# A change to a kernel

A Trainium2 kernel in Tile for eight cores. Each change is traced through the code before it is run; then its result is given, and at the end why.

## The inputs

From the reference program:

~~~python
kernel_name = 'mk_adj_resnorm_d1_adj_r2_fb550d'
_drawn_inputs = setup_float32
def setup_float32(seed: int=0):
    np.random.seed(seed)
    _w = jnp.asarray
    def _rec_inputs():
        import jax
        import jax.numpy as jnp
        _gk = jax.random.key(0)
        x = 7.22e-05 + 1 * jax.random.normal(jax.random.fold_in(_gk, 1), (2048, 512), jnp.float32)
        _w = (1.0 + jnp.arange(2048, dtype=jnp.float32)) ** (-0.5)
        _w = _w / _w.mean()
        _pij = jnp.clip(0.000976562 * _w[:, None] * _w[None, :], 0.0, 1.0)
        _a = jax.random.uniform(jax.random.fold_in(_gk, 2), (2048, 2048)) < _pij
        _a = jnp.logical_or(_a, jnp.swapaxes(_a, -1, -2))
        _a = jnp.logical_or(_a, jnp.eye(2048, dtype=bool))
        _af = _a.astype(jnp.float32)
        _d = jnp.maximum(_af.sum(-1), 1.0) ** (-0.5)
        _af = _af * _d[..., :, None] * _d[..., None, :]
        adj = _af
        return (x, adj)
    x, adj = _rec_inputs()
    def _L0_gnn_setup():
        import jax, jax.numpy as jnp
        import numpy as np
        N = 4096
        D = 512
        def adjacent_mat(adj):
            adj = adj + jnp.eye(adj.shape[0], dtype=adj.dtype)
            deg = jnp.sum(adj, axis=1)
            dinv = jnp.where(deg > 0, deg ** (-0.5), 0.0).astype(adj.dtype)
            return dinv[:, None] * adj * dinv[None, :]
        key = jax.random.key(0)
        k1, k2 = jax.random.split(key)
        x = jax.random.normal(k1, (N, D), dtype=jnp.float32)
        Coefficient2 = 1e-08 * jnp.ones((N, N), dtype=jnp.float32)
        A = jax.random.uniform(k2, (N, N), dtype=jnp.float32)
        return {'x': x, 'Coefficient2': Coefficient2, 'A': A}
    _L0_gnn_all = _L0_gnn_setup()
    _L0_gnn_in = {k: v for k, v in _L0_gnn_all.items() if k in ()}
    del _L0_gnn_all
    return {'x': x, 'adj': adj}
def setup_float32(seed=0):
    import zlib
    import numpy as np
    out = dict(_drawn_inputs(seed))
    spreads = {}
    factors = {}
    for name, (base, spread) in spreads.items():
        noise = np.random.default_rng([zlib.crc32(name.encode()), seed]).standard_normal(out[name].shape)
        drawn = base * np.exp(spread * noise) if base else spread * noise
        out[name] = jnp.asarray(drawn.astype(out[name].dtype))
    for name, factor in factors.items():
        out[name] = (out[name] * factor).astype(out[name].dtype)
    return out
def setup_inputs():
    return {k: jnp.asarray(v).astype(jnp.bfloat16) for k, v in setup_float32(0).items()}
~~~

## The kernel

This version passes the check below.

~~~python
import concourse.bass as bass
import concourse.tile as tile
from concourse import libnrt, mybir
from concourse.masks import make_identity
BF = mybir.dt.bfloat16
F32 = mybir.dt.float32
ALU = mybir.AluOpType
ACTF = mybir.ActivationFunctionType
AX = mybir.AxisListType
ET = mybir.EngineType
N, D, R, P, M = 2048, 512, 256, 128, 2
H = D // 2
G = [list(range(8))]
SYNC = mybir.DependencyInfo(mybir.DependencyClass.Sync, mybir.DependencyReason.DATA)
def input_shard_spec():
    return {"adj": (("core_a", "core_b", "hbm"), None)}
def kernel(tc, ins, outs):
    nc = tc.nc
    x, adj, out = ins["x"], ins["adj"], outs[0]
    with (
        tc.sbuf_pool(name="sbuf", bufs=1) as sb,
        tc.psum_pool(name="pst", bufs=4) as pst,
        tc.psum_pool(name="ps", bufs=1) as ps,
    ):
        T = lambda shape, dt, name: sb.tile(shape, dt, name=name)
        xp = [[T([P, 8, H], BF, f"x{h}{m}") for m in range(M)] for h in range(2)]
        ar = [T([P, N], BF, f"ar{m}") for m in range(M)]
        ac = [T([P, 8, R], BF, f"ac{m}") for m in range(M)]
        at = [T([P, 8, R], BF, f"at{m}") for m in range(M)]
        s = [T([P, 8, R], BF, f"s{m}") for m in range(M)]
        sd = [[T([P, R], BF, f"sd{m}{r}") for r in range(8)] for m in range(M)]
        NP = 26
        part = T([P, NP], F32, "part")
        pall = T([P, 8, NP], F32, "pall")
        w = [[T([P, H], BF, f"w{m}{h}") for h in range(2)] for m in range(M)]
        wall = [[T([P, 8, H], BF, f"wall{m}{h}") for h in range(2)] for m in range(M)]
        oa = T([P, D], BF, "oa")
        oalla = T([P, 8, D], BF, "oalla")
        ob = [T([P, H], BF, f"ob{b}") for b in range(2)]
        oallb = T([P, 8, D], BF, "oallb")
        xv = x[:, :].rearrange("(r m p) d -> m p r d", p=P, m=M)
        shared = [pall[:]] + [a[:] for a in ac] + [wall[m][h][:] for m in range(M) for h in range(2)]
        shared += [oalla[:]] + [oallb[:]]
        with (
            tc.collective(replica_groups=G, shared_outs=shared, sems=12) as cc,
            tc.manual_schedule(engines={ET.PE, ET.DVE, ET.Activation, ET.SP, ET.Pool}),
        ):
            def gather(dst, src, i):
                inc = cc.remote_dma_broadcast_einops(dst, src, remote_sem=cc.sems[i], repeat="R p f -> S p R f")
                cc.wait_inc(cc.sems[i], inc, acquire=[dst])
            def swap(m):
                inc = cc.remote_dma_broadcast_einops(
                    ac[m][:],
                    ar[m][:].rearrange("p (s f) -> p s f", s=8),
                    remote_sem=cc.sems[5 + m],
                    rearrange="R p S f -> S p R f",
                )
                trig = cc.triggers[-1]
                cc.wait_inc(cc.sems[5 + m], inc, acquire=[ac[m][:]])
                return trig
            def loadx(h, m, r0, r1):
                return nc.sync.dma_start(out=xp[h][m][:, r0:r1, :], in_=xv[m][:, r0:r1, h * H : (h + 1) * H])
            def after(inst, dep):
                tc.add_manual_dep(inst.ins, dep.ins.name, SYNC, reason="order of the DMA queue")
            PIECES = [(0, 0, 1024), (0, 1024, 2048), (1, 0, 1024), (1, 1024, 1536), (1, 1536, 2048)]
            for m, c0, c1 in PIECES:
                nc.sync.dma_start(out=ar[m][:, c0:c1], in_=adj[m * P : (m + 1) * P, c0:c1])
            dz = T([P, 512], BF, "dz")
            nc.vector.memset(dz[:], 0.0)
            ones = T([P, 1], BF, "ones")
            nc.vector.memset(ones[:], 1.0)
            eps = T([P, 1], F32, "eps")
            nc.vector.memset(eps[:], 1e-5)
            warm = T([P, 1], F32, "warm")
            nc.scalar.activation(warm[:], eps[:], ACTF.Sqrt)
            ident = T([P, P], BF, "ident")
            make_identity(nc, ident[:])
            z = [[None, None], [None, None]]
            z[0] = [ps.tile([P, 512], F32, name=f"z0{m}", tag=f"z0{m}") for m in range(M)]
            dps = ps.tile([P, 512], F32, name="dps", tag="dps")
            def dummy(n, cols=512):
                for _ in range(n):
                    nc.tensor.matmul(dps[:, 0:cols], dz[:, 0:P], dz[:, 0:cols], start=True, stop=True)
            cp = ps.tile([P, M, 16], F32, name="cp", tag="cp")
            junk = T([P, 1024], BF, "junk")
            pts = [[pst.tile([P, 4, R], BF, name="pt", tag="pt") for hf in range(2)] for m in range(M)]
            def colsum(m, k0, k1):
                for k in range(k0, k1):
                    nc.tensor.matmul(
                        cp[:, m, k : k + 1], ar[m][:, k * P : (k + 1) * P], ones[:], start=True, stop=True
                    )
            def transp(m, k0, k1, par):
                for k in range(k0, k1):
                    if k % 2 in par:
                        nc.tensor.transpose(
                            pts[k % 2][k // 8][:, k // 2 % 4, m * P : (m + 1) * P],
                            ar[m][:, k * P : (k + 1) * P],
                            ident[:],
                        )
            def rowsum(m, c0, mid, c1, j):
                i = min(j, 1)
                if c1 > mid:
                    nc.scalar.activation(
                        junk[:, 0 : c1 - mid], ar[m][:, mid:c1], ACTF.Copy, accum_out=part[:, 19 + 5 * m + i : 20 + 5 * m + i]
                    )
                half = (mid - c0) // 2
                jv = T([P, half], F32, f"jv{m}{j}")
                return nc.vector.scalar_tensor_tensor(
                    jv[:],
                    ar[m][:, c0 : c0 + half],
                    0.0,
                    ar[m][:, c0 + half : mid],
                    ALU.add,
                    ALU.add,
                    accum_out=part[:, 16 + 5 * m + j : 17 + 5 * m + j],
                )
            nc.vector.memset(part[:], 0.0)
            pid_a = nc.scalar.partition_id()
            pid_p = nc.gpsimd.partition_id()
            colsum(0, 0, 8)
            transp(0, 0, 8, (0, 1))
            rowsum(0, 0, 512, 1024, 0)
            colsum(0, 8, 16)
            transp(0, 8, 16, (0, 1))
            rowsum(0, 1024, 1536, 2048, 1)
            g0 = nc.vector.tensor_copy(part[:, 0:16], cp[:, 0, :])
            colsum(1, 0, 8)
            rowsum(1, 0, 640, 1024, 0)
            colsum(1, 8, 12)
            g1 = rowsum(1, 1024, 1536, 1536, 1)
            colsum(1, 12, 16)
            rowsum(1, 1536, 1920, 2048, 2)
            nc.vector.tensor_tensor(part[:, 0:16], part[:, 0:16], cp[:, 1, :], ALU.add)
            transp(1, 0, 16, (0,))
            transp(1, 0, 16, (1,))
            swap(0)
            gather(pall[:], part[:], 0)
            after(loadx(0, 0, 0, 3), g0)
            after(loadx(0, 0, 3, 8), g1)
            dummy(2)
            cpd = ps.tile([P, 512], F32, name="cpd", tag="cp")
            nc.tensor.matmul(cpd[:], dz[:, 0:P], dz[:], start=True, stop=True)
            def add(m, r0, r1):
                q = slice(r0, r1)
                a = pts[m][0][:, q, :] if r1 <= 4 else at[m][:, q, :]
                eng = nc.gpsimd if (m, r0) in ((0, 6), (1, 4)) else nc.vector
                return eng.tensor_tensor(s[m][:, q, :], a, ac[m][:, q, :], ALU.add)
            def copy_at(m, r0, r1):
                nc.scalar.copy(at[m][:, r0:r1, :], pts[m][r0 // 4][:, r0 % 4 : r0 % 4 + r1 - r0, :])
            ga = add(0, 0, 4)
            after(swap(1), ga)
            for q in [(0, 1, 0, 2), (0, 1, 2, 5), (0, 1, 5, 8), (1, 0, 0, 4), (1, 0, 4, 8), (1, 1, 0, 4), (1, 1, 4, 8)]:
                l = loadx(*q)
                if q == (0, 1, 0, 2):
                    after(l, ga)
            copy_at(0, 4, 8)
            add(0, 6, 8)
            csum = T([P, 16], F32, "csum")
            rsum = T([P, 8, M], F32, "rsum")
            deg = T([P, 16], F32, "deg")
            msk = T([P, 16], mybir.dt.uint32, "msk")
            sq = T([P, 16], F32, "sq")
            dinv = T([P, 8, M], F32, "dinv")
            nc.vector.memset(dinv[:], 0.0)
            nc.vector.reduce_sum(csum[:], pall[:, :, 0:16].rearrange("p r k -> p k r"), AX.X)
            nc.vector.reduce_sum(rsum[:], pall[:, :, 16:26].rearrange("p r (m c) -> p r m c", m=M), AX.X)
            nc.vector.scalar_tensor_tensor(
                deg[:], csum[:], 2.0, rsum[:].rearrange("p r m -> p (r m)"), ALU.add, ALU.add
            )
            nc.scalar.activation(sq[:], deg[:], ACTF.Sqrt)
            nc.vector.tensor_single_scalar(msk[:], deg[:], 0.0, ALU.is_gt)
            add(0, 4, 5)
            nc.vector.reciprocal(sq[:], sq[:])
            nc.vector.copy_predicated(dinv[:].rearrange("p r m -> p (r m)"), msk[:], sq[:])
            copy_at(1, 4, 8)
            dmy = T([P, M], F32, "dmy")
            c2 = T([P, M], F32, "c2")
            V, A = nc.vector, nc.scalar
            nc.gpsimd.tensor_copy(dmy[:], dinv[:, bass.ds(pid_p, 1), :].rearrange("p o m -> p (o m)"))
            nc.gpsimd.tensor_tensor(c2[:], dmy[:], dmy[:], ALU.mult)
            nc.gpsimd.tensor_scalar_mul(c2[:], c2[:], 2.0)
            add(1, 4, 6)
            v = [[T([P, H], F32, f"v{m}{h}") for h in range(2)] for m in range(M)]
            def own(m, h):
                nc.gpsimd.tensor_scalar_mul(
                    v[m][h][:], xp[h][m][:, bass.ds(pid_p, 1), :].rearrange("p o f -> p (o f)"), c2[:, m : m + 1]
                )
            def scale(eng, m, r):
                d = dinv[:, r, m : m + 1]
                if eng is nc.scalar:
                    nc.scalar.mul(sd[m][r][:], s[m][:, r, :], d)
                else:
                    nc.vector.tensor_scalar_mul(sd[m][r][:], s[m][:, r, :], d)
            scale(V, 0, 0)
            scale(V, 0, 1)
            scale(A, 0, 2)
            scale(V, 0, 3)
            scale(A, 0, 4)
            add(0, 5, 6)
            scale(V, 0, 7)
            scale(V, 0, 5)
            scale(A, 0, 6)
            add(1, 0, 2)
            add(1, 2, 4)
            scale(V, 1, 0)
            scale(A, 1, 1)
            scale(V, 1, 2)
            scale(A, 1, 3)
            scale(V, 1, 4)
            scale(A, 1, 5)
            add(1, 6, 8)
            scale(V, 1, 6)
            scale(A, 1, 7)
            copy_at(0, 0, 4)
            copy_at(1, 0, 4)
            own(0, 0)
            own(1, 0)
            def mm1(z, m, h, mm, r0):
                for r in range(r0, r0 + 4):
                    nc.tensor.matmul(
                        z[:, 0:H],
                        sd[mm][r][:, m * P : (m + 1) * P],
                        xp[h][mm][:, r, :],
                        start=(mm == 0 and r == 0),
                        stop=(mm == 1 and r == 7),
                    )
            def evac(z, m, h):
                nc.vector.scalar_tensor_tensor(
                    w[m][h][:], z[:, 0:H], dmy[:, m : m + 1], v[m][h][:], ALU.mult, ALU.add
                )
                gather(wall[m][h][:], w[m][h][:], 1 + 2 * h + m)
            for mm in range(M):
                for r in range(8):
                    for m in range(M):
                        nc.tensor.matmul(
                            z[0][m][:, 0:H],
                            sd[mm][r][:, m * P : (m + 1) * P],
                            xp[0][mm][:, r, :],
                            start=(mm == 0 and r == 0),
                            stop=(mm == 1 and r == 7),
                        )
            for m in range(M):
                evac(z[0][m], m, 0)
            for m in range(M):
                own(m, 1)
            z[1] = [pst.tile([P, 512], F32, name=f"z1{m}", tag="pt") for m in range(M)]
            for m, i in ((0, 0), (1, 0), (0, 1), (1, 1), (0, 2), (0, 3), (1, 2), (1, 3)):
                mm1(z[1][m], m, 1, i // 2, i % 2 * 4)
                if i == 3:
                    evac(z[1][m], m, 1)
            for m in range(M):
                for h in range(2):
                    nc.gpsimd.memset(w[m][h][:, 0:1], 0.0)
            xown = lambda h, m: xp[h][m][:, bass.ds(pid_a, 1), :].rearrange("p o f -> p (o f)")
            C = 128
            spare = [z[1][0][:, 0:C], z[1][1][:, 0:C], pst.tile([P, C], F32, name="spare", tag="pt")[:]]
            ya = [[dps[:, 0:H]], [cpd[:, 0:C], spare[0]]]
            yb = [[ps.tile([P, C], F32, name=f"yb{b}", tag=f"z0{b}")[:], spare[1 + b]] for b in range(2)]
            KS = [(mm, r) for mm in range(M) for r in range(8)]
            def finish(st, tag, meanwhile=lambda mv: None):
                mv = T([P, 2], F32, f"mv{tag}")
                sd_ = T([P, 1], F32, f"std{tag}")
                rs = T([P, 1], F32, f"rs{tag}")
                nc.vector.bn_aggr(mv[:], st[:])
                nc.scalar.activation(sd_[:], mv[:, 1:2], ACTF.Sqrt, bias=eps[:])
                meanwhile(mv)
                nc.vector.reciprocal(rs[:], sd_[:])
                return mv, rs
            nc.scalar.copy(ya[0][0], xown(0, 0))
            for c in range(2):
                nc.scalar.copy(ya[1][c], xown(1, 0)[:, c * C : (c + 1) * C])
            def fill_b(b, c):
                for h in range(2):
                    nc.scalar.copy(
                        yb[b][c][h * 64 : h * 64 + 64, :], xown(h, 1)[b * 64 : b * 64 + 64, c * C : (c + 1) * C]
                    )
            for b, c in ((0, 0), (1, 0), (0, 1)):
                fill_b(b, c)
            def tile_b(b, c, ks):
                for i in ks:
                    mm, r = KS[i]
                    for h in range(2):
                        nc.tensor.matmul(
                            yb[b][c][h * 64 : h * 64 + 64, :],
                            at[mm][:, r, P + b * 64 : P + b * 64 + 64],
                            wall[mm][h][:, r, c * C : (c + 1) * C],
                            start=False,
                            stop=(i == 15),
                            skip_group_check=True,
                            tile_position=(0, 64 * h),
                        )
            def tile_a(h, c, ks):
                cols = slice(0, H) if h == 0 else slice(c * C, (c + 1) * C)
                for i in ks:
                    mm, r = KS[i]
                    step = P if (h, i) < (1, 8) else 64
                    for p in range(0, P, step):
                        nc.tensor.matmul(
                            ya[h][c][p : p + step, :],
                            at[mm][:, r, p : p + step],
                            wall[mm][h][:, r, cols],
                            start=False,
                            stop=(i == 15),
                            skip_group_check=True,
                            **({"tile_position": (0, p)} if step < P else {}),
                        )
            EARLY = 1
            sta = T([P, 4, 6], F32, "sta")
            tile_a(0, 0, range(16))
            for c in range(2):
                nc.vector.bn_stats(sta[:, c, :], ya[0][0][:, c * C : (c + 1) * C])
            for c in range(2):
                tile_a(1, c, range(8))
            nc.tensor.matmul(yb[1][1], dz[:, 0:P], dz[:, 0:C], start=True, stop=True)
            fill_b(1, 1)
            tile_b(0, 0, range(EARLY))
            for c in range(2):
                tile_a(1, c, range(8, 16))
                nc.vector.bn_stats(sta[:, 2 + c, :], ya[1][c])
            yca = T([P, H], F32, "yca")
            mv, rs = finish(
                sta, "a", lambda mv: nc.vector.tensor_scalar(yca[:], ya[0][0], mv[:, 0:1], None, ALU.subtract)
            )
            nc.scalar.mul(oa[:, 0:H], yca[:], rs[:])
            for c in range(2):
                nc.vector.tensor_scalar(
                    oa[:, H + c * C : H + (c + 1) * C], ya[1][c], mv[:, 0:1], rs[:], ALU.subtract, ALU.mult
                )
            nc.scalar.dma_start(out=out[0:P, :], in_=oa[:])
            for b in range(2):
                stb = T([P, 4, 6], F32, f"stb{b}")
                for c in range(2):
                    tile_b(b, c, range(EARLY if (b, c) == (0, 0) else 0, 16))
                    nc.vector.bn_stats(stb[:, c, :], yb[b][c])
                nc.vector.tensor_copy(stb[0:64, 2:4, :], stb[64:128, 0:2, :])
                nc.vector.tensor_copy(stb[64:128, 2:4, :], stb[0:64, 0:2, :])
                yc = T([P, C], F32, f"yc{b}")
                mv, rs = finish(
                    stb,
                    f"b{b}",
                    lambda mv: nc.vector.tensor_scalar(yc[:], yb[b][0], mv[:, 0:1], None, ALU.subtract),
                )
                nc.scalar.mul(ob[b][:, 0:C], yc[:], rs[:])
                nc.vector.tensor_scalar(ob[b][:, C:H], yb[b][1], mv[:, 0:1], rs[:], ALU.subtract, ALU.mult)
            ov = out[:, :].rearrange("(r q) d -> q r d", r=8)
            SEM = [7, 8, 9, 10, 11, 0, 5, 6]
            steps = []
            for h in range(2):
                q = slice(h * H, (h + 1) * H)
                steps.append((ov[0:P, :, q], oalla[:, :, q], [(oalla[:, :, q], oa[:, q])]))
            for b in range(2):
                q = slice(b * 64, b * 64 + 64)
                parts = [(oallb[q, :, h * H : (h + 1) * H], ob[b][h * 64 : h * 64 + 64, :]) for h in range(2)]
                steps.append((ov[P + b * 64 : P + b * 64 + 64], oallb[q], parts))
            for arm in tc.SwitchCoreId([ET.Pool, ET.SP]):
                base = arm.logical - arm.logical % 8
                ph = lambda r: libnrt.logical_to_physical_core_id(base + r, arm.node_id_4)
                mask = lambda r: libnrt.get_dma_mask_from_physical(ph(r), ph(0))
                near = [r for r in range(1, 8) if bin(mask(r)).count("1") == 16]
                far = [r for r in range(1, 8) if r not in near]
                dst = libnrt.PhysicalAddress.from_phys(ph(0), arm.node_id_4)
                r = arm.logical - base
                for i, (_, _, parts) in enumerate(steps if r else []):
                    for every, own in parts:
                        cc.remote_dma(
                            every[:, r, :],
                            own,
                            remote_sem=cc.sems[SEM[2 * i + (r in far)]],
                            pid=dst.pnc,
                            routing_id=dst.rid,
                            dma_engine_mask=mask(r),
                        )
                if r == 0:
                    for i, (view, every, parts) in enumerate(steps):
                        if i >= 2:
                            for h, (_, own) in enumerate(parts):
                                q = P + 64 * (i - 2)
                                nc.gpsimd.dma_start(out=out[q : q + 64, h * H : (h + 1) * H], in_=own)
                        for g, grp in enumerate((near, far)):
                            total = len(parts) * sum(bin(mask(r)).count("1") for r in grp)
                            cc.wait_inc(cc.sems[SEM[2 * i + g]], total, acquire=[every[:, r, :] for r in grp])
                            todo = list(grp)
                            while todo:
                                r0 = r1 = todo.pop(0)
                                while todo and todo[0] == r1 + 1:
                                    r1 = todo.pop(0)
                                nc.sync.dma_start(out=view[:, r0 : r1 + 1, :], in_=every[:, r0 : r1 + 1, :])
~~~

## The check

Each version is built for the chip and then run in the instruction-level simulator with its race detector on. The run must end, and the outputs must be finite and agree with the reference within bounds. A version can fail by a data race, a semaphore race, a deadlock, NaN or inf, wrong values, a read of memory that it has not written, or a refusal by the build. The simulator fills memory that was never written with NaN and refuses most reads of bytes that still belong to an earlier tile. Tile gives a tile its slot at its first write; tiles of one tag take their slots in the order in which the code first writes them, while other ready work may be reordered; a deadlock over slots is found when the kernel is built.

## Change 1, to the kernel above

~~~diff
--- before.py
+++ after.py
@@ -69,10 +69,6 @@
             nc.vector.memset(dz[:], 0.0)
             ones = T([P, 1], BF, "ones")
             nc.vector.memset(ones[:], 1.0)
-            eps = T([P, 1], F32, "eps")
-            nc.vector.memset(eps[:], 1e-5)
-            warm = T([P, 1], F32, "warm")
-            nc.scalar.activation(warm[:], eps[:], ACTF.Sqrt)
             ident = T([P, P], BF, "ident")
             make_identity(nc, ident[:])
             z = [[None, None], [None, None]]
@@ -167,10 +163,8 @@
             nc.vector.scalar_tensor_tensor(
                 deg[:], csum[:], 2.0, rsum[:].rearrange("p r m -> p (r m)"), ALU.add, ALU.add
             )
-            nc.scalar.activation(sq[:], deg[:], ACTF.Sqrt)
+            nc.gpsimd.tensor_single_scalar(sq[:], deg[:], -0.5, ALU.pow)
             nc.vector.tensor_single_scalar(msk[:], deg[:], 0.0, ALU.is_gt)
-            add(0, 4, 5)
-            nc.vector.reciprocal(sq[:], sq[:])
             nc.vector.copy_predicated(dinv[:].rearrange("p r m -> p (r m)"), msk[:], sq[:])
             copy_at(1, 4, 8)
             dmy = T([P, M], F32, "dmy")
@@ -193,6 +187,7 @@
                     nc.vector.tensor_scalar_mul(sd[m][r][:], s[m][:, r, :], d)
             scale(V, 0, 0)
             scale(V, 0, 1)
+            add(0, 4, 5)
             scale(A, 0, 2)
             scale(V, 0, 3)
             scale(A, 0, 4)
@@ -253,19 +248,22 @@
                     nc.gpsimd.memset(w[m][h][:, 0:1], 0.0)
             xown = lambda h, m: xp[h][m][:, bass.ds(pid_a, 1), :].rearrange("p o f -> p (o f)")
             C = 128
-            spare = [z[1][0][:, 0:C], z[1][1][:, 0:C], pst.tile([P, C], F32, name="spare", tag="pt")[:]]
+            spare = [z[1][0][:, 0:C], z[1][1][:, 0:C], ps.tile([P, C], F32, name="spare", tag="dps")[:]]
             ya = [[dps[:, 0:H]], [cpd[:, 0:C], spare[0]]]
             yb = [[ps.tile([P, C], F32, name=f"yb{b}", tag=f"z0{b}")[:], spare[1 + b]] for b in range(2)]
             KS = [(mm, r) for mm in range(M) for r in range(8)]
-            def finish(st, tag, meanwhile=lambda mv: None):
+            def finish(st, tag):
                 mv = T([P, 2], F32, f"mv{tag}")
-                sd_ = T([P, 1], F32, f"std{tag}")
                 rs = T([P, 1], F32, f"rs{tag}")
+                nb = T([P, 1], F32, f"nb{tag}")
                 nc.vector.bn_aggr(mv[:], st[:])
-                nc.scalar.activation(sd_[:], mv[:, 1:2], ACTF.Sqrt, bias=eps[:])
-                meanwhile(mv)
-                nc.vector.reciprocal(rs[:], sd_[:])
-                return mv, rs
+                nc.gpsimd.tensor_scalar(rs[:], mv[:, 1:2], 1e-5, -0.5, ALU.add, ALU.pow)
+                nc.vector.scalar_tensor_tensor(nb[:], mv[:, 0:1], -1.0, rs[:], ALU.mult, ALU.mult)
+                return mv, rs, nb
+            def norm_v(dst, src, mv, rs, nb):
+                nc.vector.tensor_scalar(dst, src, mv[:, 0:1], rs[:], ALU.subtract, ALU.mult)
+            def norm_a(dst, src, mv, rs, nb):
+                nc.scalar.activation(dst, src, ACTF.Identity, bias=nb[:], scale=rs[:])
             nc.scalar.copy(ya[0][0], xown(0, 0))
             for c in range(2):
                 nc.scalar.copy(ya[1][c], xown(1, 0)[:, c * C : (c + 1) * C])
@@ -304,29 +302,23 @@
                             skip_group_check=True,
                             **({"tile_position": (0, p)} if step < P else {}),
                         )
-            EARLY = 1
+            EARLY = 2
             sta = T([P, 4, 6], F32, "sta")
             tile_a(0, 0, range(16))
             for c in range(2):
                 nc.vector.bn_stats(sta[:, c, :], ya[0][0][:, c * C : (c + 1) * C])
             for c in range(2):
                 tile_a(1, c, range(8))
-            nc.tensor.matmul(yb[1][1], dz[:, 0:P], dz[:, 0:C], start=True, stop=True)
-            fill_b(1, 1)
             tile_b(0, 0, range(EARLY))
             for c in range(2):
                 tile_a(1, c, range(8, 16))
                 nc.vector.bn_stats(sta[:, 2 + c, :], ya[1][c])
-            yca = T([P, H], F32, "yca")
-            mv, rs = finish(
-                sta, "a", lambda mv: nc.vector.tensor_scalar(yca[:], ya[0][0], mv[:, 0:1], None, ALU.subtract)
-            )
-            nc.scalar.mul(oa[:, 0:H], yca[:], rs[:])
-            for c in range(2):
-                nc.vector.tensor_scalar(
-                    oa[:, H + c * C : H + (c + 1) * C], ya[1][c], mv[:, 0:1], rs[:], ALU.subtract, ALU.mult
-                )
+            stats = finish(sta, "a")
+            norm_v(oa[:, 0:H], ya[0][0], *stats)
+            for c in range(2):
+                norm_a(oa[:, H + c * C : H + (c + 1) * C], ya[1][c], *stats)
             nc.scalar.dma_start(out=out[0:P, :], in_=oa[:])
+            fill_b(1, 1)
             for b in range(2):
                 stb = T([P, 4, 6], F32, f"stb{b}")
                 for c in range(2):
@@ -334,14 +326,9 @@
                     nc.vector.bn_stats(stb[:, c, :], yb[b][c])
                 nc.vector.tensor_copy(stb[0:64, 2:4, :], stb[64:128, 0:2, :])
                 nc.vector.tensor_copy(stb[64:128, 2:4, :], stb[0:64, 0:2, :])
-                yc = T([P, C], F32, f"yc{b}")
-                mv, rs = finish(
-                    stb,
-                    f"b{b}",
-                    lambda mv: nc.vector.tensor_scalar(yc[:], yb[b][0], mv[:, 0:1], None, ALU.subtract),
-                )
-                nc.scalar.mul(ob[b][:, 0:C], yc[:], rs[:])
-                nc.vector.tensor_scalar(ob[b][:, C:H], yb[b][1], mv[:, 0:1], rs[:], ALU.subtract, ALU.mult)
+                stats = finish(stb, f"b{b}")
+                norm_a(ob[b][:, 0:C], yb[b][0], *stats)
+                norm_v(ob[b][:, C:H], yb[b][1], *stats)
             ov = out[:, :].rearrange("(r q) d -> q r d", r=8)
             SEM = [7, 8, 9, 10, 11, 0, 5, 6]
             steps = []
~~~

### Trace

1. The diff, in order.
 - Setup: `eps`, `warm` and the early `Sqrt` on ACT go.
 - Degree: `sq` comes from a Pool `ALU.pow` instead of an ACT `Sqrt` plus a DVE `reciprocal`; `add(0, 4, 5)` leaves this place.
 - Scale list: `add(0, 4, 5)` reappears after `scale(V, 0, 1)`.
 - `spare`: third element moves from pool `pst`, tag `pt`, to pool `ps`, tag `dps` (one slot).
 - `finish`: Pool pow for `rs`, DVE for a new `nb`; new helpers `norm_v`, `norm_a`.
 - `EARLY` becomes 2; the zero matmul into `yb[1][1]` goes; `fill_b(1, 1)` moves behind the output DMA of `oa`.
 - Normalisations of `oa` and `ob` are rewritten; `yca` and `yc` go.

2. Removed names. `eps` was read by `warm` and by the `Sqrt` in `finish`, both deleted. `warm`, `sd_`, `yca` and `yc` have no reader left. `norm_a` takes its bias from `nb`, not `eps`. No dangling name remains.

3. Degree on Pool. `nc.gpsimd.tensor_single_scalar(sq[:], deg[:], -0.5, ALU.pow)` has both operands [128, 16] F32 in SBUF, so the ban on GpSimd touching PSUM is not met. The Trainium skill does not say which engines take `pow`; nothing printed forbids it here. Values: `deg` is column sums plus 2.0 plus row sums, and `adj` is non-negative, so `deg` is at least 2 and the power is finite. `sq` is written whole before `copy_predicated` reads it, and the Pool-to-DVE dependency is on a tracked tile.

4. Could Pool block there? Ahead of the pow on Pool stand the sends and `add(0, 6, 8)`, which needs `copy_at(0, 4, 8)` on ACT and `ac[0]`. The pow needs `deg`, whose DVE predecessors are `ga`, the `dinv` memset and the two reductions of `pall`. None of these needs a later Pool instruction. The next Pool work, the copy to `dmy`, needs `dinv`, which needs `sq`, already issued. The chain runs forward only.

5. Moved `add(0, 4, 5)`. With r1 = 5 it reads `at[0][:, 4:5, :]`, written by `copy_at(0, 4, 8)`, still earlier in the code. Its first reader is `scale(A, 0, 4)`, two calls after the new place. The skipped ones, `scale(V, 0, 0)` and `scale(V, 0, 1)`, read rows 0 and 1 from `add(0, 0, 4)`. Write precedes read.

6. Slot of the new `spare`. Tag `dps` has one slot, and `dps` still serves as `ya[0][0]` when `ps.tile` is called. Does that give a cycle or a stale access? The slot is taken at first write. With the zero matmul deleted, the first write is the first copy of `fill_b(1, 1)`. Accesses of `dps` in code order: `dummy(2)`, the ACT copy of `xown(0, 0)`, `tile_a(0, 0, range(16))`, two `bn_stats`, and `norm_v(oa[:, 0:H], ya[0][0], *stats)`. All precede `fill_b(1, 1)`. ACT waits there for the DVE `norm_v`; that waits for `rs` from Pool, which waits for `mv`, from `bn_stats` after `tile_a(1, c, range(8, 16))`. PE reaches those before any `tile_b(1, 1, ...)`; only `tile_b(0, 0, range(2))` stands among them, with `yb[0][0]` filled earlier. No instruction in that chain comes after the fill on its own queue, so no cycle.

7. Had the old place of `fill_b(1, 1)` been kept, ACT would have waited for a later `norm_v`, whose bank was still in use. The move behind `nc.scalar.dma_start(out=out[0:P, :], in_=oa[:])` puts the fill after `norm_v` in the code.

8. Written-bits for `yb[1][1]`. The deleted matmul with `start=True` set the bits before the fill, and `tile_b` uses `start=False`. Are the bits set now? By the Trainium skill's PSUM page, ACT writes do not change the bits; a matmul without the first flag adds where a bit is set and overwrites where it is clear. The old slot in `pt` had held bf16 transposes, which left the bits clear. The new slot is the `dps` bank: `dummy(2)` writes all 512 columns on 128 partitions with `start=True`, setting every bit. Later matmuls into that bank are `tile_a(0, 0, ...)` with `start=False`, which clear nothing. Columns 0 to 127 are therefore set, and the first `tile_b(1, 1)` trip adds onto the seed.

9. Is the seed complete? `fill_b(1, 1)` copies h = 0 to partitions 0-63 and h = 1 to 64-127, each over 128 columns: the whole [128, 128] tile. No NaN residue reaches an accumulate. The seed comes from `xown(h, 1)[64:128, 128:256]`, the same bytes as earlier.

10. `spare[0]` and `spare[1]` still are `z1[0]` and `z1[1]` with columns 0 to 255 written by `mm1`. Pool `pst` now has six tiles over four slots instead of seven, so pressure falls. Pool `ps` adds no bank.

11. `EARLY = 2`. First call runs i = 0, 1, that is (0,0) and (0,1); the later one runs 2 to 15 for (b, c) = (0, 0), 0 to 15 for the others. Every term appears once and `stop` falls on 15. The wall tiles read early, `wall[0][0]` and `wall[0][1]`, were already consumed by the preceding `tile_a` calls.

12. `finish`. `rs` = (var + 1e-5)^-0.5 on Pool from SBUF `mv`; `nb` = mean * -1.0 * rs on DVE. Both are [128, 1] F32, written before their readers. `norm_v` gives (x - mean) * rs; `norm_a` gives x * rs + nb, the same number. `norm_a`'s source is PSUM F32, legal for ACT; `norm_v` has one PSUM tensor and two F32 pointer scalars, legal for DVE. Pool's preceding memsets of `w` columns wait on sends already issued, so they do not depend on `finish`.

13. Bank collisions. For `oa`: DVE reads the `dps` bank, ACT reads `cpd` and `z1[0]`. For b = 0: ACT reads tag `z00`, DVE reads `z1[1]`. For b = 1: ACT reads tag `z01`, DVE reads the `dps` bank. Each pair is on separate banks, and `fill_b(1, 1)` is ordered behind `norm_v` by the tile release.

14. Output side. `oa` is written in three column ranges, 0-255, 256-383, 384-511; `ob[b]` in 0-127 and 128-255. Both are complete before their DMA. The semaphore list `SEM` and the remote counts are untouched.

15. Weighing. The riskiest new access is the accumulate into `yb[1][1]` in the reused `dps` bank; it is closed by `dummy(2)` for the bits and by the place of `fill_b(1, 1)` after `norm_v` for the slot. The remaining doubt is the acceptance of `ALU.pow` on Pool. No fault was found, so the forecast is that the version passes.

Verdict before the run: it passes the check (chance of passing: 85 in 100).

### Result

The version was refused by the build.

~~~text
AssertionError: tensor_scalar on nc.gpsimd: op0=pow and op1=bypass must each be one of bypass, add, subtract, mult, max, min, is_equal, is_gt, is_ge, is_le, is_lt, the Pool engine's TENSOR_SCALAR op set (neuron-cc: NCC_IXCG966 "Instruction engine check failed (Pool)"; a bit-vector op pair is a Vector-engine-only form there, NCC_IBIR766). not_equal and the bit-vector ops run on nc.vector.tensor_scalar; divide, pow, mod and abs_max on neither engine's tensor_scalar
~~~

## Trying a fix

The build refused a `tensor_scalar` on `nc.gpsimd` with op0=pow and op1=bypass. That pair belongs to the changed degree line, `nc.gpsimd.tensor_single_scalar(sq[:], deg[:], -0.5, ALU.pow)`, the first `pow` built. The message puts `pow` outside the Pool set and on neither engine's `tensor_scalar`, so moving the call to `nc.vector` cures nothing. The new line in `finish`, with `ALU.add, ALU.pow`, has the same slip in op1 and is called three times. A repair must supply the power -0.5 at both places from accepted instructions, such as a `Sqrt` on ACT and a `reciprocal` on DVE, as the passing kernel used. In `finish` the `Sqrt` takes its bias from the tile `eps`, as in the passing kernel, so that tile and its memset return. The new `spare`, `EARLY`, `nb`, the helpers and the moved calls stay.

~~~diff
--- before.py
+++ after.py
@@ -70,4 +70,6 @@
             ones = T([P, 1], BF, "ones")
             nc.vector.memset(ones[:], 1.0)
+            eps = T([P, 1], F32, "eps")
+            nc.vector.memset(eps[:], 1e-5)
             ident = T([P, P], BF, "ident")
             make_identity(nc, ident[:])
@@ -164,6 +166,7 @@
                 deg[:], csum[:], 2.0, rsum[:].rearrange("p r m -> p (r m)"), ALU.add, ALU.add
             )
-            nc.gpsimd.tensor_single_scalar(sq[:], deg[:], -0.5, ALU.pow)
+            nc.scalar.activation(sq[:], deg[:], ACTF.Sqrt)
             nc.vector.tensor_single_scalar(msk[:], deg[:], 0.0, ALU.is_gt)
+            nc.vector.reciprocal(sq[:], sq[:])
             nc.vector.copy_predicated(dinv[:].rearrange("p r m -> p (r m)"), msk[:], sq[:])
             copy_at(1, 4, 8)
@@ -258,5 +261,6 @@
                 nb = T([P, 1], F32, f"nb{tag}")
                 nc.vector.bn_aggr(mv[:], st[:])
-                nc.gpsimd.tensor_scalar(rs[:], mv[:, 1:2], 1e-5, -0.5, ALU.add, ALU.pow)
+                nc.scalar.activation(rs[:], mv[:, 1:2], ACTF.Sqrt, bias=eps[:])
+                nc.vector.reciprocal(rs[:], rs[:])
                 nc.vector.scalar_tensor_tensor(nb[:], mv[:, 0:1], -1.0, rs[:], ALU.mult, ALU.mult)
                 return mv, rs, nb
~~~

Both powers become a `Sqrt` and an in-place `reciprocal`, forms the passing kernel already built. `eps` adds four bytes of data per partition. ACT issues each `Sqrt` before the `norm_a` that needs it, and before `fill_b(1, 1)` in the case of `oa`, so no queue cycle arises. The refusal came early, so it may hide a fault in the `dps` slot used by `spare`, its written-bits, or the `Identity` call; the slot and bit accounts hold on recounting. Chance of passing: 86 in 100.

The patched version passed the check.

The pass shows that with both powers replaced the version builds, and that nothing behind them fails the check; the patched version was not run on a chip. The patch cures the fault for the check. It gives up computing the roots on Pool and brings `eps` back, while `warm` stays removed. Both printed places with `ALU.pow` are mended. The run tested the hunks together, so neither is proven alone.

## Why change 1 failed

The deciding rule is in the message alone: Pool's `tensor_scalar` takes only the listed operators, and a power is on neither engine's `tensor_scalar`. Before the change no printed `tensor_scalar` asked for a power, because each inverse root was a `Sqrt` on ACT followed by a `reciprocal` on DVE. The call in `finish` was not reached by the build; that it would be refused too follows from the same list, though no run tested it alone.

On a chip. The build refuses this version, so no program exists and nothing reaches a chip.

The trace in hindsight. Step 3 met the very line and let it go, with "nothing printed forbids it here" as its ground: silence was taken as permission. It checked memory space, shape and values, and left the operator unproved. Step 12 passed the second power the same way. Step 15 named the doubt but gave it little weight.

The printed code could not prove the refusal, but it gave a warning. Pool arithmetic in the passing kernel uses only `ALU.add`, `ALU.mult` and `tensor_scalar_mul`. The Trainium skill's engine table under "Trainium Architecture — The Big Picture" also lists sqrt as not for VectorE and gives transcendentals to ScalarE.

The patched version keeps the `spare` tile in tag `dps`, `EARLY = 2` and the later `fill_b(1, 1)`, and it passes, so the slot and written-bits conclusions of steps 6, 8 and 9 hold under the check. Step 5 miscounts: `scale(A, 0, 4)` is the third call after the new place of `add(0, 4, 5)`, not the second. Its conclusion, that the write precedes the read, holds.

To carry over. When a change gives a `tensor_scalar`, or a form such as `tensor_single_scalar` that is built as one, a new operator or a new engine, check both operators against that engine's allowed set, apart from shape and memory; `pow` is in neither Pool's nor VectorE's `tensor_scalar` set.
